# A change to a kernel

A Trainium2 kernel in raw Bass. Each change is traced through the code before it is run; then its result is given, and at the end why.

## The inputs

The reference program's inputs, by name, type and shape:

~~~text
x: float32 [32, 64, 128]
ctx_1024: float32 [32, 128, 128]
L0_xattn_ln_l_w: float32 [128]
L0_xattn_ln_l_b: float32 [128]
L0_xattn_ln_c_w: float32 [128]
L0_xattn_ln_c_b: float32 [128]
L0_xattn_Wq: float32 [128, 1024]
L0_xattn_Wkv: float32 [128, 2048]
L0_xattn_Wo: float32 [1024, 128]
L0_xattn_bo: float32 [128]
L0_attn_wq: float32 [128, 1024]
L0_attn_wk: float32 [128, 1024]
L0_attn_wv: float32 [128, 1024]
L0_attn_wo: float32 [1024, 128]
L0_attn_proj: float32 [64, 64]
L0_attn_w1: float32 [128, 512]
L0_attn_b1: float32 [512]
L0_attn_w2: float32 [512, 128]
L0_attn_b2: float32 [128]
L0_attn_g1: float32 [128]
L0_attn_beta1: float32 [128]
L0_attn_g2: float32 [128]
L0_attn_beta2: float32 [128]
L0_ffn_gate_w: float32 [8, 128]
L0_ffn_gate_b: float32 [8]
L0_ffn_expert_bias: float32 [8]
L0_ffn_w1: float32 [8, 128, 512]
L0_ffn_b1: float32 [8, 512]
L0_ffn_w2: float32 [8, 512, 128]
L0_ffn_b2: float32 [8, 128]
~~~

## The kernel

This version passes the check below. Parts that the changes do not touch are left out, as marked.

~~~python
import concourse.bass as bass
from concourse import mybir
from contextlib import ExitStack
NB, NL, D = 32, 64, 128
NC = 128
H, DH = 16, 64
INNER = H * DH
FF = 512
NE = 8
P = 128
NG = NB // 2
BG = NB // NG
LAG = 4
NT = NB * NL // P
RING = 4
NS = -(-(NT + NE - 1) // RING) * RING
REC = 2 * D + 1
NOBODY = 2 * NB * NL - 1
# ... lines 19 to 21 left out
class Banks:
# ... lines 23 to 25 left out
        self.before = dict.fromkeys(self.uses, before) if isinstance(before, int) else before
    def bank(self, chunk):
        return self.place[chunk][0]
    def count(self, chunk, g):
        bank, use = self.place[chunk]
# ... lines 31 to 34 left out
        last = {}
        for bank, uses in [self.place[chunk]] + [(self.place[c][0], self.place[c][1] + 1) for c in reads]:
            last[bank] = max(uses, last.get(bank, 0))
        return [(bank, g * self.uses[bank] + (self.before[bank] + uses)) for bank, uses in last.items()]
def perceiver_layer(nc, x, ctx, wts, out, slots):
    F32 = mybir.dt.float32
    F32R = mybir.dt.float32r
    U32 = mybir.dt.uint32
# ... lines 43 to 46 left out
    x_v = x.rearrange("b n d -> (b n) d").rearrange("(g p) d -> g p d", p=P)
# ... lines 48 to 61 left out
    with es:
        def sb(name, shape, dt=F32):
            return es.enter_context(nc.sbuf_tensor(name, shape, dt))
        def sem(name):
            return es.enter_context(nc.semaphore(name))
        ident = sb("ident", [P, P])
# ... lines 68 to 70 left out
        attn_weights = sb("attn_weights", [P, H * P + 4 * INNER])
        absorbed = attn_weights[:, 0:H * P].rearrange("p (h d) -> p h d", h=H)
        wo_x, wq_phi, wk_phi, wo_l = (
            attn_weights[:, H * P + n * INNER:H * P + (n + 1) * INNER] for n in range(4))
        wo_x, wo_l = (w.rearrange("p (c n) -> p c n", n=P) for w in (wo_x, wo_l))
# ... lines 76 to 83 stand in the diff
        ctx_in = sb("ctx_in", [P, BG, D])
        z_in = sb("z_in", [P, 1 + BG, D])
        lat_t = sb("lat_t", [P, P])
        ctx_t = sb("ctx_t", [P, BG * NC])
        ctx_hi, ctx_lo = (sb(f"ctx_{part}", [P, BG * NC], F32R) for part in ("hi", "lo"))
        t_hi, t_lo = (sb(f"t_{part}", [P, H, P], F32R) for part in ("hi", "lo"))
        clipped = sb("clipped", [P, 2, 512])
        probs = sb("probs", [P, BG, H * NL])
        v_x = sb("v_x", [P, BG, H, DH + 1])
        o_x = sb("o_x", [P, INNER])
        ot_x = sb("ot_x", [P, INNER])
# ... lines 95 to 102 left out
        v_l = sb("v_l", [P, H, DH + 1])
        a_t = sb("a_t", [P, 2, 8, NL])
        o_l = sb("o_l", [P, INNER])
        ot_l = sb("ot_l", [P, INNER])
# ... lines 107 to 109 left out
        f_t = sb("f_t", [P, P])
        g_t = sb("g_t", [P, 4, P])
        f_sum = sb("f_sum", [P, D])
# ... lines 113 to 121 stand in the diff
        expert_m8 = sb("expert_m8", [P, NE])
        thresholds = sb("thresholds", [P, NT])
        tile_no = sb("tile_no", [P, NS])
        earlier_expert = sb("earlier_expert", [P, NE, NE])
        earlier_row = sb("earlier_row", [P, P])
        ones = sb("ones", [P, P])
        iota_e = sb("iota_e", [P, NE])
        tile_ends = sb("tile_ends", [1, NS, NE])
        work = [sb(f"work{n}", [P, NT * NE]) for n in range(4)]
        chosen = sb("chosen", [P, NT, NE])
# ... lines 132 to 137 left out
        empty_record = sb("empty_record", [P, REC])
# ... lines 139 to 146 left out
        e_b2 = sb("e_b2", [P, NE * D])
# ... lines 148 to 165 left out
        den_l = sb("den_l", [P, 2, 4])
        rden_x, rden_l = sb("rden_x", [P, 2, 4]), sb("rden_l", [P, 2, 4])
        ps = [es.enter_context(nc.psum_tensor(f"bank{n}", [P, 512], F32)) for n in range(8)]
# ... lines 169 to 188 stand in the diff
        in_step, x_step, l_step = sem("in_step"), sem("x_step"), sem("l_step")
        var_in_ready, rstd_in_ready = sem("var_in_ready"), sem("rstd_in_ready")
        var_x1_ready, rstd_x1_ready = sem("var_x1_ready"), sem("rstd_x1_ready")
# ... lines 192 to 202 left out
        empty_ready = sem("empty_ready")
        routing_consts = sem("routing_consts")
# ... lines 205 to 209 left out
        z_loaded = [sem(f"z_loaded{r}") for r in range(RING)]
        rest_loaded = [sem(f"rest_loaded{r}") for r in range(RING)]
# ... lines 212 to 226 stand in the diff
                step(*pairs(s))
        def on(g, work, *args):
# ... lines 229 to 237 left out
            tiles(NS // RING - 1, False, True)
        @block.sync
# ... lines 240 to 264 stand in the diff
            for n in range(8):
                sp.wait_ge(bank_filled[n], 2)
            sp.dma_start(e_w2[:], wts["e_w2"].rearrange("e f d -> (e f) d").rearrange("(k p) d -> p k d", p=P))\
              .then_inc(e_w2_loaded, 16)
            sp.dma_start(e_w1[:], wts["e_w1"].rearrange("e d f -> d e f")).then_inc(e_w1_loaded, 16)
            sp.wait_ge(slots_written, 16 * NT)
            for stage in (XB, LB):
                sp.wait_ge(bank_filled[stage.bank("out")], stage.count("out", NG - 1) + 1)
            for r in range(RING):
                sp.dma_start(slot_z[:, r, :], slots_v[r, :, 0:D]).then_inc(z_loaded[r], 16)
                sp.dma_start(slot_rest[:, r, :], slots_v[r, :, D:REC]).then_inc(rest_loaded[r], 16)
            with sp.Fori(1, NS // RING) as i:
                for r in range(RING):
                    bank = E.bank(("z", r))
                    sp.wait_ge(bank_filled[bank], E.count(("z", r), i - 1) + 1)
                    sp.dma_start(slot_z[:, r, :], slots_v[RING * i + r, :, 0:D]).then_inc(z_loaded[r], 16)
                    sp.wait_ge(rest_loaded[r], 16 * i)
                    sp.dma_start(slot_rest[:, RING * i + r, :], slots_v[RING * i + r, :, D:REC])\
                      .then_inc(rest_loaded[r], 16)
            for r in range(RING):
                sp.wait_ge(tokens_written[r], 16 * (NS // RING))
# ... lines 286 to 321 stand in the diff
                for bank, count in stage.needs(name, reads, g):
                    pe.wait_ge(bank_drained[bank], count)
                bank = stage.bank(name)
                return ps[bank], bank_filled[bank]
            def in_sbuf(stage, names, g):
# ... lines 327 to 329 left out
                for bank, name in counts.items():
                    pe.wait_ge(bank_drained[bank], stage.count(name, g) + 1)
# ... lines 332 to 348 left out
            def x_t(g, k):
                bank, filled = chunk(XF, ("t", k), g, ["lat"] if k == 0 else [])
                for m in range(4):
                    last = mm(bank[:, m * P:(m + 1) * P], absorbed[:, 4 * k + m, :], lat_t[:],
                              start=True, stop=True)
                last.then_inc(filled, 1)
            def x_scores(g, b, c):
                bank, filled = chunk(XF, ("S", b, c), g, ["ctx", ("t", 2 * c), ("t", 2 * c + 1)])
                pe.wait_ge(ctx_split, g + 1)
                split_product(bank, [part[:, b * NC:(b + 1) * NC] for part in (ctx_hi, ctx_lo)],
                              [part[:, 8 * c:8 * c + 8, b * NL:(b + 1) * NL] for part in (t_hi, t_lo)])\
# ... lines 360 to 365 stand in the diff
                bank, filled = chunk(XB, ("heads", q), g)
                if q == 0:
                    pe.wait_ge(probs_ready, g * (2 * BG) + 2 * BG)
                    in_sbuf(XF, [("V", 0, 0), ("V", 0, 1), ("V", 1, 0), ("V", 1, 1)], g)
                for m in range(4):
                    h = 4 * q + m
                    for b in range(BG):
                        last = mm(bank[b * NL:(b + 1) * NL, m * (DH + 1):(m + 1) * (DH + 1)],
                                  probs[:, b, h * NL:(h + 1) * NL], v_x[:, b, h, :],
                                  start=True, stop=True)
                last.then_inc(filled, 1)
            def turn(g, stage, o, c):
                bank, filled = chunk(stage, ("T", c), g, [("heads", 2 * c), ("heads", 2 * c + 1)])
                for m in range(4):
                    last = nc.tensor.transpose(bank[:, m * P:(m + 1) * P],
                                               o[:, (4 * c + m) * P:(4 * c + m + 1) * P], ident[:])
# ... lines 382 to 387 stand in the diff
                last.then_inc(filled, 1)
            def l_inputs(g):
                turn_inputs(LF, "h", g, [h_z[:]], h_z_ready)
            def l_qk(g, k):
                bank, filled = chunk(LF, ("qk", k), g, ["h"] if k == 0 else [])
                w = wq_phi if k < 2 else wk_phi
                for m in range(4):
                    c = 4 * (k % 2) + m
                    last = mm(bank[:, m * P:(m + 1) * P], w[:, c * P:(c + 1) * P], h_t[:],
                              start=True, stop=True)
# ... lines 398 to 403 stand in the diff
            def l_scores(g):
                banks = [chunk(LF, ("A", par), g, [("qk", k) for k in range(4)]) for par in range(2)]
                waits_alone()
                last = {}
                for c in range(8):
                    for b, par in ((0, 0), (1, 1), (0, 1), (1, 0)):
                        rows = slice(par * DH, (par + 1) * DH)
                        tok = slice(b * NL, (b + 1) * NL)
                        last[par] = mm(banks[par][0][tok, c * NL:(c + 1) * NL], k_t[rows, c, tok], q_t[rows, c, tok],
                                       start=True, stop=True)
                for par in range(2):
                    last[par].then_inc(banks[par][1], 1)
            def l_av(g, part):
# ... lines 417 to 421 left out
                for m in range(4):
                    for b, half in ((0, 0), (1, 1), (0, 1), (1, 0)):
                        rows = slice(b * NL, (b + 1) * NL)
# ... lines 425 to 431 left out
            def f_up(g):
                bank, filled = chunk(F, "w1", g, ["h"])
                for c in range(4):
                    last = mm(bank[:, c * P:(c + 1) * P], w1[:, c * P:(c + 1) * P], f_t[:],
                              start=True, stop=True)
                last.then_inc(filled, 1)
            def f_down(g):
                bank, filled = chunk(F, "w2", g, ["w1"])
                for c in range(4):
                    last = mm(bank[:, 0:D], g_t[:, c, :], w2[:, c, :], start=(c == 0), stop=(c == 3))
                last.then_inc(filled, 1)
            def r_inputs(g):
                turn_inputs(F, "zr", g, [z_r[:]], z_r_ready)
# ... lines 445 to 451 stand in the diff
                on(lf, l_inputs)
# ... lines 453 to 467 stand in the diff
                on(lb, turn, LB, o_l, 0)
                on(xf, x_scores, 0, 0)
                on(lb, turn, LB, o_l, 1)
                on(xf, x_values, 0, 0)
                on(lf, l_values, 0)
                on(xb, turn, XB, o_x, 0)
                on(lb, out_projection, LB, ot_l, wo_l)
                on(xf, x_values, 0, 1)
                on(xb, turn, XB, o_x, 1)
                on(xf, x_scores, 0, 1)
                on(f, f_down)
                on(lf, l_scores)
                on(xb, out_projection, XB, ot_x, wo_x)
                on(xf, x_scores, 1, 0)
                on(xf, x_values, 1, 0)
                on(lf, l_values, 1)
                on(f, r_inputs)
                on(xf, x_scores, 1, 1)
                on(xf, x_values, 1, 1)
                on(f, r_gate)
# ... lines 488 to 492 left out
            mm(bank[:, NT * NE:2 * NT * NE], ones[:], flat, start=True, stop=True).then_inc(filled, 1)
            def e_z(i, r):
                pe.wait_ge(z_loaded[r], 16 * i + 16)
                bank, filled = chunk(E, ("z", r), i)
                nc.tensor.transpose(bank[:, 0:P], slot_z[:, r, :], ident[:]).then_inc(filled, 1)
# ... lines 498 to 528 left out
            pe.wait_ge(experts_known, 1)
            pe.wait_ge(e_w2_loaded, 16)
# ... lines 531 to 555 stand in the diff
                return ps[bank], bank_drained[bank]
            def taken(stage, name, g):
                act.wait_ge(bank_drained[stage.bank(name)], stage.count(name, g) + 1)
            def copy_out(stage, name, g, dst, src=lambda bank: bank[:]):
                bank, drained = filled(stage, name, g)
                nc.scalar.activation(dst, src(bank), ACT.Copy).then_inc(drained, 1)
            def x_context(g):
                bank, drained = filled(XF, "ctx", g)
                for dst in (ctx_t, ctx_hi):
# ... lines 565 to 567 left out
            def x_t(g, k):
                bank, _ = filled(XF, ("t", k), g)
                nc.scalar.activation(t_hi[:, 4 * k:4 * k + 4, :], bank[:].rearrange("p (m t) -> p m t", m=4),
                                     ACT.Copy).then_inc(t_hi_ready, 1)
# ... lines 572 to 597 left out
            def f_gelu(g):
                bank, drained = filled(F, "w1", g)
                for c in range(4):
                    last = nc.scalar.activation(g_t[:, c, :], bank[:, c * P:(c + 1) * P], ACT.Gelu,
                                                bias=cols[:, 8 + c:9 + c])
# ... lines 603 to 613 stand in the diff
                on(xf, x_values, 0, 0)
                on(lf, l_values, 0)
                on(xb, x_turned, 0)
                on(f, f_gelu)
                on(xb, x_turned, 1)
                on(xf, x_values, 0, 1)
                on(xf, x_exp, 0, 1)
                on(xf, x_exp, 1, 0)
                on(xf, x_values, 1, 0)
                on(lf, l_values, 1)
                on(xf, x_exp, 1, 1)
                on(xf, x_values, 1, 1)
# ... lines 626 to 632 left out
            def e_first(i, r, expert):
                if not (isinstance(i, int) and i == 0 and r < 2):
                    bank = E.bank(("z", r))
                    act.wait_ge(bank_filled[bank], E.count(("z", r), i) + 1)
                nc.scalar.activation(w1_now[:, r % 2, :], e_w1[:, expert, :], ACT.Copy).then_inc(w1_now_ready, 1)
# ... lines 638 to 651 left out
        def _(dve):
# ... lines 653 to 657 left out
            V.memset(minus_half[:], -0.5).then_inc(consts_ready, 1)
            def waits_alone():
                dve.sem_inc(dve_waits_passed, 1)
# ... lines 661 to 669 left out
            def filled(stage, name, g):
                bank = stage.bank(name)
                dve.wait_ge(bank_filled[bank], stage.count(name, g) + 1)
                return ps[bank], bank_drained[bank]
            def taken(stage, name, g):
                dve.wait_ge(bank_drained[stage.bank(name)], stage.count(name, g) + 1)
            def var_once(dst, var):
                return V.tensor_scalar(dst, var, EPS, None, ALU.add)
            def var_twice(dst, var):
# ... lines 679 to 687 stand in the diff
                waits_alone()
                V.bn_stats(st_in[:, 0, :], state[:, g, :])
# ... lines 690 to 698 left out
            def in_normalise(g):
                if not (isinstance(g, int) and g == 0):
                    dve.wait_ge(bank_filled[XF.bank("ctx")], XF.count("ctx", g - 1) + 1)
# ... lines 702 to 711 left out
            def x_t_low(g, k):
                bank, drained = filled(XF, ("t", k), g)
                dve.wait_ge(t_hi_ready, g * 4 + (k + 1))
                V.tensor_tensor(t_lo[:, 4 * k:4 * k + 4, :], bank[:].rearrange("p (m t) -> p m t", m=4),
                                t_hi[:, 4 * k:4 * k + 4, :].bitcast(F32), ALU.subtract).then_inc(drained, 1)
# ... lines 717 to 729 left out
            def l_mask(g, par):
                bank, drained = filled(LF, ("A", par), g)
                V.tensor_tensor(a_t[:, par, :, :], bank[:].rearrange("p (c t) -> p c t", t=NL),
                                causal[:].unsqueeze(1).to_broadcast([P, 8, NL]), ALU.mult).then_inc(drained, 1)
            def divide_heads(g, stage, q, dst, own, eps=None):
# ... lines 735 to 741 left out
                else:
                    own.land(g, V.reciprocal(r, heads[:, :, DH]))
                V.tensor_tensor(dst[:, q * 256:(q + 1) * 256].rearrange("p (h e) -> p h e", e=DH),
                                heads[:, :, 0:DH], r.unsqueeze(2).to_broadcast([P, 4, DH]),
                                ALU.mult).then_inc(drained, 1)
            def row_stats(g, src, st, mv, own):
                waits_alone()
                own.land(g, V.bn_stats(st[:], src))
# ... lines 750 to 755 stand in the diff
                V.tensor_tensor(zf[:], bank[:, 0:D], records[:, g, 0:D], ALU.add).then_inc(drained, 1)
                taken(LB, "out", g)
# ... lines 758 to 762 left out
            def x_finish(g):
                bank, drained = filled(XB, "out", g)
                dve.wait_ge(bo_added, g + 1)
                V.tensor_tensor(state[:, g, :], bank[:, 0:D], x_plus_bo[:], ALU.add).then_inc(drained, 1)
# ... lines 767 to 770 left out
            def x_normalise(g):
                dve.wait_ge(rstd_x1_ready, g + 1)
                normalise(records[:, g, 0:D], state[:, g, :], mv_x1, rstd_x1[:, 0:1])
                normalise(h_z[:], state[:, g, :], mv_x1, rstd_x1[:, 1:2]).then_inc(h_z_ready, 1)
            def f_finish(g):
# ... lines 776 to 780 left out
                row_stats(g, records[:, g, D:2 * D], st_r, mv_r, of_f)
                var_once(var_r[:], mv_r[:, 1:2]).then_inc(var_r_ready, 1)
            def r_normalise(g):
                dve.wait_ge(rstd_r_ready, g + 1)
                normalise(records[:, g, 0:D], records[:, g, D:2 * D], mv_r, rstd_r[:, 0:1])
                normalise(z_r[:], records[:, g, D:2 * D], mv_r, rstd_r[:, 0:1]).then_inc(z_r_ready, 1)
            def r_turned(g):
                bank, drained = filled(F, "zr", g)
                V.tensor_copy(zr_t[:], bank[:, 0:P]).then_inc(drained, 1)
# ... lines 790 to 815 stand in the diff
                on(xf, x_clip, 0, 1)
                on(lf, l_mask, 0)
                on(lb, l_normalise)
                on(f, f_finish)
                on(xb, x_finish)
                on(f, r_normalise)
                on(xf, x_clip, 1, 0)
                on(lf, l_mask, 1)
                on(xb, x_normalise)
                on(f, r_turned)
                on(gi, in_normalise)
# ... lines 827 to 855 stand in the diff
                of_route.land(0, instruction)
            def by_tile(tile):
                return tile[:].rearrange("p (t e) -> p t e", e=NE)
            def over_tiles(row):
                return row.unsqueeze(1).to_broadcast([P, NT, NE])
            w = [by_tile(t) for t in work]
            taken(F, "gate", NG - 1)
# ... lines 863 to 887 left out
            V.tensor_tensor(b, bank[:, 0:NT * NE].rearrange("p (t e) -> p t e", e=NE), a, ALU.add).then_inc(drained, 1)
# ... lines 889 to 909 left out
            def e_relu(i, r, expert):
                bank, drained = filled(E, ("hB", r), i)
                for m in range(2):
                    b1 = gate_b1_t[:, bass.ds(expert * 4 + (NE + 2 + m), 1)]
                    last = V.tensor_scalar(hid_t[:, r % 2, 2 + m, :], bank[:, m * P:(m + 1) * P], b1, 0.0,
# ... lines 915 to 920 stand in the diff
                V.tensor_copy(token_no[:, r:r + 1], slot_rest[:, RING * i + r, D:].bitcast(U32))
                V.tensor_tensor(x2_b2[:, r % 2, :], slot_rest[:, RING * i + r, 0:D], e_b2[:, bass.ds(expert * D, D)],
# ... lines 923 to 944 left out
        @block.gpsimd
        def _(pool):
# ... lines 947 to 957 stand in the diff
                G.affine_select(out=part, in_=part, compare_op=ALU.is_ge, fill=0.0, base=0,
                                pattern=[[1, NL]], channel_multiplier=-1).then_inc(causal_half, 1)
# ... lines 960 to 995 stand in the diff
                taken(XF, "ctx", g)
                G.tensor_tensor(ctx_lo[:], ctx_t[:], ctx_hi[:].bitcast(F32), ALU.subtract).then_inc(ctx_split, 1)
            def l_split(g):
                taken(LF, "h", g)
                pool.sem_inc(pool_waits_passed, 1)
                G.tensor_copy(h_hi[:], h_t[:]).then_inc(h_hi_ready, 1)
                pool.wait_ge(h_hi_ready, g + 1)
                G.tensor_tensor(h_lo[:], h_t[:], h_hi[:].bitcast(F32), ALU.subtract).then_inc(h_split, 1)
            def add_b2(g):
                taken(LB, "out", g)
                if not (isinstance(g, int) and g == 0):
                    taken(F, "w2", g - 1)
                G.tensor_tensor(zf_b2[:], zf[:], b2_row[:], ALU.add).then_inc(b2_added, 1)
# ... lines 1009 to 1011 left out
                power(var_r[:], rstd_r[:], var_r_ready, rstd_r_ready, g, 1)
            def rstd_of_z(g):
# ... lines 1014 to 1020 stand in the diff
                on(gi, rstd_of_in)
                on(lb, rstd_of_z)
# ... lines 1023 to 1029 stand in the diff
            pool.wait_ge(z_r_ready, NG)
            for t in range(NT):
                pool.indirect_dma_start(slots, bass.IndirectOffsetOnAxis(ap=slot_of[:, t:t + 1], axis=0),
                                        records[:, t, :], None).then_inc(slots_written, 16)
            def tiles(i, first, last):
                for r in range(RING):
                    pool.wait_ge(bank_drained[E.bank(("y", r))], E.count(("y", r), i) + 1)
                    pool.sem_inc(pool_waits_passed, 1)
# ... lines 1038 to 1042 left out
_WEIGHTS = {
# ... lines 1044 to 1051 left out
def kernel(**inputs):
# ... lines 1053 to 1063 left out
    wts = {short: dram(name) for short, name in _WEIGHTS.items()}
# ... lines 1065 to 1069 left out
~~~

## The check

Each version is built for the chip and then run in the instruction-level simulator with its race detector on. The run must end, and the outputs must be finite and agree with the reference within bounds. A version can fail by a data race, a semaphore race, a deadlock, NaN or inf, wrong values, a read of memory that it has not written, or a refusal by the build. The simulator fills memory that was never written with NaN and refuses most reads of bytes that still belong to an earlier tile.

## Change 1, to the kernel above

~~~diff
--- before.py
+++ after.py
@@ -76,8 +76,7 @@
         wv_hi, wv_lo = (sb(f"wv_{part}", [P, 2, INNER], F32R) for part in ("hi", "lo"))
         w1 = sb("w1", [P, FF])
         w2 = sb("w2", [P, 4, P])
-        proj2 = sb("proj2", [P, DH])
-        cols = sb("cols", [P, 12])
+        proj_diag = sb("proj_diag", [P, P])
         bo_row = sb("bo_row", [P, D])
         b2_row = sb("b2_row", [P, D])
         state = sb("state", [P, NB // 2, D])
@@ -113,9 +112,9 @@
         records = sb("records", [P, NT, REC])
         z_r = sb("z_r", [P, D])
         zr_t = sb("zr_t", [P, P])
-        gate_in = sb("gate_in", [NE, D])
-        b1_in = sb("b1_in", [NE * 4, P])
-        gate_b1_t = sb("gate_b1_t", [P, NE + NE * 4])
+        rows_in = sb("rows_in", [NE + NE * 4 + 12, P])
+        rows_t = sb("rows_t", [P, NE + NE * 4 + 12])
+        gate_b1_t, cols = rows_t[:, 0:NE + NE * 4], rows_t[:, NE + NE * 4:]
         gate_b_row = sb("gate_b_row", [P, NE])
         expert_bias_row = sb("expert_bias_row", [P, NE])
         logits = sb("logits", [P, NT, NE])
@@ -169,20 +168,26 @@
         raw = {n: e_w1[:, 2 * k:2 * k + 2, :].rearrange("p a b -> p (a b)")
                for k, n in enumerate(("Wq", "Wk", "wq", "wk"))}
         raw_t = {n: e_w2[:, 8 * k:8 * k + 8, :] for k, n in enumerate(("Wq", "Wk", "wq", "wk"))}
-        wv_raw = probs
+        wv_raw = {"x": ot_x, "l": ot_l}
+        turn_bank = {("Wq", 0): 0, ("Wq", 1): 1, ("Wk", 0): 2, ("Wk", 1): 7,
+                     ("wq", 0): 3, ("wq", 1): 4, ("wk", 0): 5, ("wk", 1): 6}
+        absorbed_bank = {(0, 0): 0, (0, 1): 1, (1, 0): 2, (1, 1): 7}
         bank_filled = [sem(f"bank_filled{n}") for n in range(8)]
         bank_drained = [sem(f"bank_drained{n}") for n in range(8)]
         ident_zeroed = sem("ident_zeroed")
         causal_half = sem("causal_half")
         consts_ready = sem("consts_ready")
         rows_loaded = sem("rows_loaded")
-        raw_loaded = sem("raw_loaded")
-        weights_loaded = sem("weights_loaded")
+        raw_x_loaded, raw_l_loaded = sem("raw_x_loaded"), sem("raw_l_loaded")
+        wv_loaded = {"x": sem("wv_x_loaded"), "l": sem("wv_l_loaded")}
+        weights_loaded, e_b2_loaded = sem("weights_loaded"), sem("e_b2_loaded")
+        wv_hi_ready = sem("wv_hi_ready")
+        proj_zeroed, proj_loaded = sem("proj_zeroed"), sem("proj_loaded")
         wv_split, ctx_split, h_split = sem("wv_split"), sem("ctx_split"), sem("h_split")
         t_hi_ready, h_hi_ready = sem("t_hi_ready"), sem("h_hi_ready")
         table_in = sem("table_in")
-        cols_loaded = sem("cols_loaded")
-        x_first_loaded, x_loaded = sem("x_first_loaded"), sem("x_loaded")
+        small_loaded, rows_ready = sem("small_loaded"), sem("rows_ready")
+        x_first_loaded, x_second_loaded, x_loaded = sem("x_first_loaded"), sem("x_second_loaded"), sem("x_loaded")
         ctx_loaded = sem("ctx_loaded")
         pe_waits_passed, dve_waits_passed = sem("pe_waits_passed"), sem("dve_waits_passed")
         pool_waits_passed = sem("pool_waits_passed")
@@ -212,15 +217,14 @@
         w1_now_ready = sem("w1_now_ready")
         b2_ready = sem("b2_ready")
         tokens_written = [sem(f"tokens_written{r}") for r in range(RING)]
-        RAW = ("Wq", "Wk", "wq", "wk")
-        NRAW, NWTS, NCOLS, NROWS = 8, 6, 12, 5
+        NWTS, NSMALL, NROWS = 4, 11, 4
         block = es.enter_context(nc.Block())
         def steps(engine, step):
             def pairs(s):
                 return [s - lag if 0 <= s - lag < NG else None for lag in range(LAG + 1)] \
                     + [s + 1 if s + 1 < NG else None]
             for s in range(LAG):
-                step(*pairs(s))
+                step(*pairs(s), prep=s)
             with engine.Fori(LAG, NG - 1) as s:
                 step(s, s - 1, s - 2, s - 3, s - 4, s + 1)
             for s in range(NG - 1, NG + LAG):
@@ -240,25 +244,26 @@
         def _(sp):
             sp.dma_start(state[:, 0, :], x_v[0]).then_inc(x_first_loaded, 16)
             sp.dma_start(ctx_in[:], ctx_v[0]).then_inc(ctx_loaded, 16)
-            sp.dma_start(raw["Wq"], wts["Wq"]).then_inc(raw_loaded, 16)
-            sp.dma_start(raw["Wk"], wts["Wkv"][:, 0:INNER]).then_inc(raw_loaded, 16)
-            sp.dma_start(raw["wq"], wts["wq"]).then_inc(raw_loaded, 16)
-            sp.dma_start(raw["wk"], wts["wk"]).then_inc(raw_loaded, 16)
+            sp.dma_start(raw["Wq"], wts["Wq"]).then_inc(raw_x_loaded, 16)
+            sp.dma_start(raw["Wk"], wts["Wkv"][:, 0:INNER]).then_inc(raw_x_loaded, 16)
+            sp.dma_start(wv_raw["x"][:], wts["Wkv"][:, INNER:2 * INNER]).then_inc(wv_loaded["x"], 16)
+            sp.dma_start(raw["wq"], wts["wq"]).then_inc(raw_l_loaded, 16)
+            sp.dma_start(raw["wk"], wts["wk"]).then_inc(raw_l_loaded, 16)
+            sp.wait_ge(proj_zeroed, 1)
             for half in range(2):
-                sp.dma_start(proj2[half * DH:(half + 1) * DH, :], wts["proj"]).then_inc(raw_loaded, 16)
-            sp.dma_start(gate_in[:], wts["gate_w"]).then_inc(raw_loaded, 16)
-            sp.dma_start(b1_in[:], wts["e_b1"].rearrange("e f -> (e f)").rearrange("(k p) -> k p", p=P))\
-              .then_inc(raw_loaded, 16)
-            sp.dma_start(wv_raw[:, 0, :], wts["Wkv"][:, INNER:2 * INNER]).then_inc(weights_loaded, 16)
+                part = slice(half * DH, (half + 1) * DH)
+                sp.dma_start(proj_diag[part, part], wts["proj"]).then_inc(proj_loaded, 16)
+            sp.dma_start(state[:, 1, :], x_v[1]).then_inc(x_second_loaded, 16)
             sp.dma_start(wo_x[:], wts["Wo"].rearrange("(c p) n -> p c n", p=P)).then_inc(weights_loaded, 16)
-            sp.dma_start(wv_raw[:, 1, :], wts["wv"]).then_inc(weights_loaded, 16)
+            sp.dma_start(wv_raw["l"][:], wts["wv"]).then_inc(wv_loaded["l"], 16)
+            sp.dma_start(state[:, 2:, :], x_v[2:NG].rearrange("g p d -> p g d")).then_inc(x_loaded, 16)
             sp.dma_start(wo_l[:], wts["wo"].rearrange("(c p) n -> p c n", p=P)).then_inc(weights_loaded, 16)
             sp.dma_start(w1[:], wts["w1"]).then_inc(weights_loaded, 16)
             sp.dma_start(w2[:], wts["w2"].rearrange("(c p) n -> p c n", p=P)).then_inc(weights_loaded, 16)
-            sp.dma_start(state[:, 1:, :], x_v[1:NG].rearrange("g p d -> p g d")).then_inc(x_loaded, 16)
             with sp.Fori(1, NG) as g:
                 sp.wait_ge(z_in_ready, g)
                 sp.dma_start(ctx_in[:], ctx_v[g]).then_inc(ctx_loaded, 16)
+            sp.dma_start(e_b2[:], wts["e_b2"].rearrange("e d -> (e d)").partition_broadcast(P)).then_inc(e_b2_loaded, 16)
             sp.wait_ge(empty_ready, 3)
             sp.dma_start(slots_v.rearrange("n p c -> p n c"),
                          empty_record[:].unsqueeze(1).to_broadcast([P, NS, REC])).then_inc(slots_emptied, 16)
@@ -286,36 +291,50 @@
         @block.tensor
         def _(pe):
             mm = nc.tensor.matmul
+            def turn_weights(name, half):
+                bank = turn_bank[name, half]
+                for m in range(4):
+                    c = 4 * half + m
+                    last = nc.tensor.transpose(ps[bank][:, m * P:(m + 1) * P], raw[name][:, c * P:(c + 1) * P], ident[:])
+                last.then_inc(bank_filled[bank], 1)
+            def absorb(group):
+                for m in range(4):
+                    c = 4 * group + m
+                    for par in range(2):
+                        rows = slice(par * DH, (par + 1) * DH)
+                        bank = absorbed_bank[group, par]
+                        last = mm(ps[bank][:, m * P:(m + 1) * P], raw_t["Wq"][rows, c, :], raw_t["Wk"][rows, c, :],
+                                  start=True, stop=True)
+                        if m == 3:
+                            last.then_inc(bank_filled[bank], 1)
+            def turn_local(name):
+                pe.wait_ge(raw_l_loaded, 16 * 2)
+                for half in range(2):
+                    turn_weights(name, half)
+            def project_local(name, half):
+                bank = turn_bank[name, half]
+                pe.wait_ge(proj_loaded, 16 * 2)
+                for n in range(2):
+                    pe.wait_ge(bank_drained[turn_bank[name, n]], 1)
+                for m in range(4):
+                    last = mm(ps[bank][:, m * P:(m + 1) * P], raw_t[name][:, 4 * half + m, :], proj_diag[:],
+                              start=True, stop=True)
+                last.then_inc(bank_filled[bank], 1)
             pe.wait_ge(consts_ready, 2)
-            pe.wait_ge(raw_loaded, 16 * NRAW)
-            for n in range(8):
-                for m in range(4):
-                    c = 4 * (n % 2) + m
-                    last = nc.tensor.transpose(ps[n][:, m * P:(m + 1) * P],
-                                               raw[RAW[n // 2]][:, c * P:(c + 1) * P], ident[:])
-                last.then_inc(bank_filled[n], 1)
-            for n in range(8):
-                pe.wait_ge(bank_drained[n], 1)
-            for n in range(8):
-                par = slice((n % 2) * DH, (n % 2 + 1) * DH)
-                if n < 4:
-                    for m in range(4):
-                        c = 4 * (n // 2) + m
-                        last = mm(ps[n][:, m * P:(m + 1) * P], raw_t["Wq"][par, c, :],
-                                  raw_t["Wk"][par, c, :], start=True, stop=True)
-                else:
-                    for c in range(8):
-                        last = mm(ps[n][:, c * DH:(c + 1) * DH], raw_t[RAW[n // 2]][par, c, :],
-                                  proj2[par, :], start=True, stop=True)
-                last.then_inc(bank_filled[n], 1)
-            pe.wait_ge(bank_drained[7], 2)
-            nc.tensor.transpose(ps[7][:, 0:NE], gate_in[:], ident[0:NE, 0:NE])
-            nc.tensor.transpose(ps[7][:, NE:NE + 4 * NE], b1_in[:], ident[0:4 * NE, 0:4 * NE])\
-              .then_inc(bank_filled[7], 1)
-            for n in range(8):
-                pe.wait_ge(bank_drained[n], 3 if n == 7 else 2)
-            pe.wait_ge(weights_loaded, 16 * NWTS)
-            pe.wait_ge(wv_split, 2)
+            pe.wait_ge(small_loaded, 16 * NSMALL)
+            nc.tensor.transpose(ps[7][:, 0:rows_in.shape[0]], rows_in[:], ident[0:rows_in.shape[0], 0:rows_in.shape[0]])\
+                .then_inc(bank_filled[7], 1)
+            pe.wait_ge(raw_x_loaded, 16 * 2)
+            pe.wait_ge(bank_drained[7], 1)
+            for name in ("Wq", "Wk"):
+                for half in range(2):
+                    turn_weights(name, half)
+            for bank in (0, 1, 2, 7):
+                pe.wait_ge(bank_drained[bank], 2 if bank == 7 else 1)
+            for group in range(2):
+                absorb(group)
+            for bank in (0, 1, 2, 7):
+                pe.wait_ge(bank_drained[bank], 3 if bank == 7 else 2)
             def waits_alone():
                 pe.sem_inc(pe_waits_passed, 1)
             def chunk(stage, name, g, reads=()):
@@ -360,6 +379,8 @@
                     .then_inc(filled, 1)
             def x_values(g, b, c):
                 bank, filled = chunk(XF, ("V", b, c), g)
+                if isinstance(g, int) and g == 0:
+                    pe.wait_ge(wv_split, 1)
                 split_product(bank, [part[:, b * NC:(b + 1) * NC] for part in (ctx_hi, ctx_lo)],
                               [part[:, 0, c * 512:(c + 1) * 512] for part in (wv_hi, wv_lo)]).then_inc(filled, 1)
             def x_pv(g, q):
@@ -382,6 +403,8 @@
                 last.then_inc(filled, 1)
             def out_projection(g, stage, ot, wo):
                 bank, filled = chunk(stage, "out", g, [("T", 0), ("T", 1)])
+                if isinstance(g, int) and g == 0:
+                    pe.wait_ge(weights_loaded, 16 * NWTS)
                 for c in range(8):
                     last = mm(bank[:, 0:D], ot[:, c * P:(c + 1) * P], wo[:, c, :],
                               start=(c == 0), stop=(c == 7))
@@ -398,6 +421,8 @@
                 last.then_inc(filled, 1)
             def l_values(g, c):
                 bank, filled = chunk(LF, ("v", c), g)
+                if isinstance(g, int) and g == 0:
+                    pe.wait_ge(wv_split, 2)
                 pe.wait_ge(h_split, g + 1)
                 split_product(bank, (h_hi[:], h_lo[:]),
                               [part[:, 1, c * 512:(c + 1) * 512] for part in (wv_hi, wv_lo)]).then_inc(filled, 1)
@@ -445,7 +470,7 @@
             def r_gate(g):
                 bank, filled = chunk(F, "gate", g, ["zr"])
                 mm(bank[:, 0:NE], zr_t[:], gate_b1_t[:, 0:NE], start=True, stop=True).then_inc(filled, 1)
-            def step(xf, xb, lf, lb, f, gi):
+            def step(xf, xb, lf, lb, f, gi, prep=None):
                 on(lb, l_av, 0)
                 on(xf, x_latents)
                 on(f, f_inputs)
@@ -453,15 +478,25 @@
                 on(xb, x_pv, 0)
                 on(xf, x_context)
                 on(xf, x_t, 0)
+                if prep == 0:
+                    turn_local("wq")
                 on(lf, l_qk, 0)
                 on(xb, x_pv, 1)
                 on(xf, x_t, 1)
+                if prep == 0:
+                    turn_local("wk")
                 on(lf, l_qk, 1)
                 on(lb, l_av, 1)
                 on(xf, x_t, 2)
+                if prep == 0:
+                    project_local("wq", 0)
+                    project_local("wq", 1)
                 on(lf, l_qk, 2)
                 on(xb, x_pv, 2)
                 on(xf, x_t, 3)
+                if prep == 0:
+                    project_local("wk", 0)
+                    project_local("wk", 1)
                 on(lf, l_qk, 3)
                 on(f, f_up)
                 on(xb, x_pv, 3)
@@ -531,25 +566,40 @@
             tile_steps(pe, tiles)
         @block.scalar
         def _(act):
+            act.dma_start(rows_in[0:NE, :], wts["gate_w"]).then_inc(small_loaded, 16)
+            act.dma_start(rows_in[NE:5 * NE, :], wts["e_b1"].rearrange("e f -> (e f)").rearrange("(k p) -> k p", p=P))\
+               .then_inc(small_loaded, 16)
             for n, name in enumerate(["ln_l_w", "ln_l_b", "ln_c_w", "ln_c_b", "g1", "beta1", "g2", "beta2"]):
-                act.dma_start(cols[:, n:n + 1], wts[name].rearrange("(p a) -> p a", a=1)).then_inc(cols_loaded, 16)
-            for c in range(4):
-                act.dma_start(cols[:, 8 + c:9 + c], wts["b1"][c * P:(c + 1) * P].rearrange("(p a) -> p a", a=1))\
-                   .then_inc(cols_loaded, 16)
-            for n in range(0, 8, 2):
-                act.wait_ge(bank_filled[n], 1)
-                nc.scalar.activation(raw_t[RAW[n // 2]][:, 0:4, :], ps[n][:].rearrange("p (c m) -> p c m", m=P),
-                                     ACT.Copy).then_inc(bank_drained[n], 1)
-            for n in range(0, 8, 2):
-                act.wait_ge(bank_filled[n], 2)
-                if n < 4:
-                    dst = absorbed[:, 8 * (n // 2):8 * (n // 2) + 8:2, :]
-                    src = ps[n][:].rearrange("p (c m) -> p c m", m=P)
-                else:
-                    dst = (wq_phi if n == 4 else wk_phi)[:].rearrange("p (c h e) -> p c h e", h=2, e=DH)[:, :, 0, :]
-                    src = ps[n][:].rearrange("p (c e) -> p c e", e=DH)
-                nc.scalar.activation(dst, src, ACT.Copy).then_inc(bank_drained[n], 1)
-            act.wait_ge(cols_loaded, 16 * NCOLS)
+                act.dma_start(rows_in[5 * NE + n:5 * NE + n + 1, :], wts[name].rearrange("(a p) -> a p", a=1))\
+                   .then_inc(small_loaded, 16)
+            act.dma_start(rows_in[5 * NE + 8:5 * NE + 12, :], wts["b1"].rearrange("(c p) -> c p", p=P))\
+               .then_inc(small_loaded, 16)
+            def weights_turned(name, half, count):
+                bank = turn_bank[name, half]
+                act.wait_ge(bank_filled[bank], count)
+                nc.scalar.activation(raw_t[name][:, 4 * half:4 * half + 4, :],
+                                     ps[bank][:].rearrange("p (c m) -> p c m", m=P), ACT.Copy)\
+                    .then_inc(bank_drained[bank], 1)
+            def absorbed_heads(group, par, count):
+                bank = absorbed_bank[group, par]
+                act.wait_ge(bank_filled[bank], count)
+                nc.scalar.activation(absorbed[:, 8 * group + par:8 * group + 8:2, :],
+                                     ps[bank][:].rearrange("p (c m) -> p c m", m=P), ACT.Copy)\
+                    .then_inc(bank_drained[bank], 1)
+            def local_projected(name, half):
+                bank = turn_bank[name, half]
+                act.wait_ge(bank_filled[bank], 2)
+                w = {"wq": wq_phi, "wk": wk_phi}[name]
+                nc.scalar.activation(w[:, half * 512:(half + 1) * 512], ps[bank][:], ACT.Copy)\
+                    .then_inc(bank_drained[bank], 1)
+            def values_high(part, slot):
+                act.wait_ge(wv_loaded[part], 16)
+                nc.scalar.activation(wv_hi[:, slot, :], wv_raw[part][:], ACT.Copy).then_inc(wv_hi_ready, 1)
+            weights_turned("Wq", 0, 1)
+            weights_turned("Wk", 0, 1)
+            absorbed_heads(0, 0, 2)
+            absorbed_heads(1, 0, 2)
+            act.wait_ge(rows_ready, 1)
             def filled(stage, name, g):
                 bank = stage.bank(name)
                 act.wait_ge(bank_filled[bank], stage.count(name, g) + 1)
@@ -603,11 +653,18 @@
                 last.then_inc(drained, 1)
                 nc.scalar.activation(exp_of_zero[:], zero[:], ACT.Exp).then_inc(table_in, 1)
                 act.wait_ge(table_in, g + 1)
-            def step(xf, xb, lf, lb, f, gi):
+            def step(xf, xb, lf, lb, f, gi, prep=None):
                 on(xf, x_context)
                 for k in range(4):
                     on(xf, x_t, k)
                     on(lf, l_exp, k)
+                    if prep == 0:
+                        (lambda: values_high("x", 0), lambda: weights_turned("wq", 0, 1),
+                         lambda: weights_turned("wk", 0, 1), lambda: local_projected("wq", 0))[k]()
+                if prep == 0:
+                    local_projected("wk", 0)
+                if prep == 1:
+                    values_high("l", 1)
                 on(lb, l_turned, 0)
                 on(lb, l_turned, 1)
                 on(xf, x_exp, 0, 0)
@@ -679,9 +736,28 @@
                 return V.tensor_scalar(dst, var, 1.0 + EPS, EPS * EPS, ALU.mult, ALU.add)
             def normalise(dst, src, mv, rstd):
                 return V.tensor_scalar(dst, src, mv[:, 0:1], rstd, ALU.subtract, ALU.mult)
+            def weights_turned(name, half, count):
+                bank = turn_bank[name, half]
+                dve.wait_ge(bank_filled[bank], count)
+                V.tensor_copy(raw_t[name][:, 4 * half:4 * half + 4, :],
+                              ps[bank][:].rearrange("p (c m) -> p c m", m=P)).then_inc(bank_drained[bank], 1)
+            def absorbed_heads(group, par, count):
+                bank = absorbed_bank[group, par]
+                dve.wait_ge(bank_filled[bank], count)
+                V.tensor_copy(absorbed[:, 8 * group + par:8 * group + 8:2, :],
+                              ps[bank][:].rearrange("p (c m) -> p c m", m=P)).then_inc(bank_drained[bank], 1)
+            def local_projected(name, half):
+                bank = turn_bank[name, half]
+                dve.wait_ge(bank_filled[bank], 2)
+                w = {"wq": wq_phi, "wk": wk_phi}[name]
+                V.tensor_copy(w[:, half * 512:(half + 1) * 512], ps[bank][:]).then_inc(bank_drained[bank], 1)
+            def values_low(part, slot):
+                dve.wait_ge(wv_hi_ready, slot + 1)
+                V.tensor_tensor(wv_lo[:, slot, :], wv_raw[part][:], wv_hi[:, slot, :].bitcast(F32), ALU.subtract)\
+                    .then_inc(wv_split, 1)
             def in_stats(g):
-                if isinstance(g, int) and g == 0:
-                    dve.wait_ge(x_first_loaded, 16)
+                if isinstance(g, int) and g < 2:
+                    dve.wait_ge((x_first_loaded, x_second_loaded)[g], 16)
                 else:
                     dve.wait_ge(x_loaded, 16)
                 dve.wait_ge(ctx_loaded, 16 * g + 16)
@@ -750,6 +826,8 @@
                 waits_alone()
                 own.land(g, V.bn_aggr(mv[:], st[:]))
             def l_finish(g):
+                if isinstance(g, int) and g == 0:
+                    dve.wait_ge(rows_loaded, 16 * NROWS)
                 bank, drained = filled(LB, "out", g)
                 if not (isinstance(g, int) and g == 0):
                     dve.wait_ge(b2_added, g)
@@ -790,26 +868,38 @@
             def r_logits(g):
                 bank, drained = filled(F, "gate", g)
                 V.tensor_tensor(logits[:, g, :], bank[:, 0:NE], gate_b_row[:], ALU.add).then_inc(drained, 1)
-            def step(xf, xb, lf, lb, f, gi):
+            def step(xf, xb, lf, lb, f, gi, prep=None):
                 on(xf, affine_out, XF, "lat", lat_t, 0)
                 on(lf, affine_out, LF, "h", h_t, 4)
                 on(lb, divide_heads, LB, 0, o_l, of_l, 1e-6)
                 on(xb, divide_heads, XB, 0, o_x, of_x)
                 on(lb, divide_heads, LB, 2, o_l, of_l, 1e-6)
                 on(xf, x_t_low, 0)
+                if prep == 0:
+                    values_low("x", 0)
+                if prep == 1:
+                    values_low("l", 1)
                 on(f, affine_out, F, "h", f_t, 6)
                 on(xb, divide_heads, XB, 1, o_x, of_x)
                 on(lf, l_phi, 0)
                 on(xf, x_t_low, 1)
+                if prep == 0:
+                    weights_turned("wq", 1, 1)
                 on(lf, l_phi, 1)
                 on(lb, divide_heads, LB, 1, o_l, of_l, 1e-6)
                 on(xf, x_t_low, 2)
+                if prep == 0:
+                    weights_turned("wk", 1, 1)
                 on(lb, divide_heads, LB, 3, o_l, of_l, 1e-6)
                 on(lf, l_phi, 2)
                 on(xb, divide_heads, XB, 2, o_x, of_x)
                 on(xf, x_t_low, 3)
+                if prep == 0:
+                    local_projected("wq", 1)
                 on(lf, l_phi, 3)
                 on(xf, x_clip, 0, 0)
+                if prep == 0:
+                    local_projected("wk", 1)
                 on(xb, divide_heads, XB, 3, o_x, of_x)
                 on(gi, in_stats)
                 on(lb, l_finish)
@@ -827,29 +917,16 @@
                 on(xf, x_clip, 1, 1)
                 on(f, r_logits)
             in_stats(0)
-            for n in range(1, 8, 2):
-                dve.wait_ge(bank_filled[n], 1)
-                V.tensor_copy(raw_t[RAW[n // 2]][:, 4:8, :],
-                              ps[n][:].rearrange("p (c m) -> p c m", m=P)).then_inc(bank_drained[n], 1)
+            dve.wait_ge(bank_filled[7], 1)
+            V.tensor_copy(rows_t[:], ps[7][:, 0:rows_in.shape[0]]).then_inc(bank_drained[7], 1)
+            dve.wait_ge(bank_drained[7], 1)
+            dve.sem_inc(rows_ready, 1)
             in_normalise(0)
-            for n in range(1, 8, 2):
-                dve.wait_ge(bank_filled[n], 2)
-                if n < 4:
-                    dst = absorbed[:, 8 * (n // 2) + 1:8 * (n // 2) + 8:2, :]
-                    src = ps[n][:].rearrange("p (c m) -> p c m", m=P)
-                else:
-                    dst = (wq_phi if n == 5 else wk_phi)[:].rearrange("p (c h e) -> p c h e", h=2, e=DH)[:, :, 1, :]
-                    src = ps[n][:].rearrange("p (c e) -> p c e", e=DH)
-                V.tensor_copy(dst, src).then_inc(bank_drained[n], 1)
-            dve.wait_ge(bank_filled[7], 3)
-            V.tensor_copy(gate_b1_t[:], ps[7][:, 0:5 * NE]).then_inc(bank_drained[7], 1)
-            dve.wait_ge(cols_loaded, 16 * NCOLS)
+            weights_turned("Wq", 1, 1)
+            weights_turned("Wk", 1, 2)
+            absorbed_heads(0, 1, 2)
+            absorbed_heads(1, 1, 3)
             dve.wait_ge(consts_ready, 2)
-            dve.wait_ge(rows_loaded, 16 * NROWS)
-            dve.wait_ge(weights_loaded, 16 * NWTS)
-            V.tensor_copy(wv_hi[:], wv_raw[:]).then_inc(wv_split, 1)
-            dve.wait_ge(wv_split, 1)
-            V.tensor_tensor(wv_lo[:], wv_raw[:], wv_hi[:].bitcast(F32), ALU.subtract).then_inc(wv_split, 1)
             steps(dve, step)
             of_route = Own(route_step, 1 << 30)
             def now(instruction):
@@ -915,6 +992,8 @@
                                            ALU.add, ALU.max)
                 last.then_inc(drained, 1)
             def e_finish(i, r, expert):
+                if isinstance(i, int) and (i, r) == (0, 0):
+                    dve.wait_ge(e_b2_loaded, 16)
                 dve.wait_ge(rest_loaded[r], 16 * i + 16)
                 if not (isinstance(i, int) and i == 0):
                     dve.wait_ge(tokens_written[r], 16 * i)
@@ -947,11 +1026,11 @@
             G = nc.gpsimd
             G.memset(ident[:], 0.0).then_inc(ident_zeroed, 1)
             G.memset(causal[:], 1.0).then_inc(ident_zeroed, 1)
+            G.memset(proj_diag[:], 0.0).then_inc(proj_zeroed, 1)
             pool.dma_start(bo_row[:], wts["bo"].partition_broadcast(P)).then_inc(rows_loaded, 16)
             pool.dma_start(b2_row[:], wts["b2"].partition_broadcast(P)).then_inc(rows_loaded, 16)
             pool.dma_start(gate_b_row[:], wts["gate_b"].partition_broadcast(P)).then_inc(rows_loaded, 16)
             pool.dma_start(expert_bias_row[:], wts["expert_bias"].partition_broadcast(P)).then_inc(rows_loaded, 16)
-            pool.dma_start(e_b2[:], wts["e_b2"].rearrange("e d -> (e d)").partition_broadcast(P)).then_inc(rows_loaded, 16)
             pool.wait_ge(ident_zeroed, 2)
             for half in range(2):
                 part = causal[half * NL:(half + 1) * NL, :]
@@ -960,36 +1039,19 @@
                 pool.wait_ge(causal_half, half + 1)
             G.affine_select(out=ident[:], in_=ident[:], compare_op=ALU.not_equal, fill=1.0, base=0,
                             pattern=[[-1, P]], channel_multiplier=1).then_inc(consts_ready, 1)
-            G.memset(empty_record[:], 0.0).then_inc(empty_ready, 1)
-            pool.wait_ge(empty_ready, 1)
-            G.iota(empty_record[:, 2 * D:REC].bitcast(U32), pattern=[[0, 1]], base=NOBODY,
-                   channel_multiplier=0).then_inc(empty_ready, 1)
-            pool.wait_ge(empty_ready, 2)
-            G.iota(records[:, :, 2 * D:REC].bitcast(U32), pattern=[[P, NT], [0, 1]], base=0, channel_multiplier=1)
-            for tile, start, stride in ((expert_m8, -NE, 1), (iota_e, 0, 1), (thresholds, 0, P), (tile_no, 0, 1)):
-                G.iota(tile[:], pattern=[[stride, tile.shape[1]]], base=start, channel_multiplier=0,
-                       allow_small_or_imprecise_dtypes=True)
-            G.memset(ones[:], 1.0)
-            G.memset(earlier_row[:], 1.0)
-            G.memset(earlier_expert[:], 1.0).then_inc(empty_ready, 1)
-            pool.wait_ge(empty_ready, 3)
-            G.affine_select(out=earlier_row[:], in_=earlier_row[:], compare_op=ALU.is_ge, fill=0.0, base=-1,
-                            pattern=[[1, P]], channel_multiplier=-1)
-            G.affine_select(out=earlier_expert[:], in_=earlier_expert[:], compare_op=ALU.is_ge, fill=0.0, base=-1,
-                            pattern=[[1, NE], [-1, NE]], channel_multiplier=0).then_inc(routing_consts, 1)
-            pool.wait_ge(routing_consts, 1)
-            pool.wait_ge(consts_ready, 2)
-            pool.wait_ge(rows_loaded, 16 * NROWS)
             def power(var, rstd, ready, powered, g, n):
                 pool.wait_ge(ready, g + 1)
                 G.tensor_tensor(rstd, var, minus_half[:, 0:n], ALU.pow).then_inc(powered, 1)
             def taken(stage, name, g):
                 pool.wait_ge(bank_drained[stage.bank(name)], stage.count(name, g) + 1)
             def add_bo(g):
-                if isinstance(g, int) and g == 0:
-                    pool.wait_ge(x_first_loaded, 16)
+                if isinstance(g, int) and g < 2:
+                    pool.wait_ge((x_first_loaded, x_second_loaded)[g], 16)
                 else:
                     pool.wait_ge(x_loaded, 16)
+                if isinstance(g, int) and g == 0:
+                    pool.wait_ge(rows_loaded, 16 * NROWS)
+                else:
                     taken(XB, "out", g - 1)
                 G.tensor_tensor(x_plus_bo[:], state[:, g, :], bo_row[:], ALU.add).then_inc(bo_added, 1)
             def x_context_low(g):
@@ -1014,7 +1076,7 @@
                 power(var_z[:], rstd_z[:], var_z_ready, rstd_z_ready, g, 1)
             def rstd_of_x1(g):
                 power(var_x1[:], rstd_x1[:], var_x1_ready, rstd_x1_ready, g, 2)
-            def step(xf, xb, lf, lb, f, gi):
+            def step(xf, xb, lf, lb, f, gi, prep=None):
                 on(xb, add_bo)
                 on(xf, x_context_low)
                 on(lf, l_split)
@@ -1023,7 +1085,26 @@
                 on(f, rstd_of_r)
                 on(lb, add_b2)
                 on(xb, rstd_of_x1)
+            pool.wait_ge(consts_ready, 2)
             rstd_of_in(0)
+            G.memset(empty_record[:], 0.0).then_inc(empty_ready, 1)
+            pool.wait_ge(empty_ready, 1)
+            G.iota(empty_record[:, 2 * D:REC].bitcast(U32), pattern=[[0, 1]], base=NOBODY,
+                   channel_multiplier=0).then_inc(empty_ready, 1)
+            pool.wait_ge(empty_ready, 2)
+            G.iota(records[:, :, 2 * D:REC].bitcast(U32), pattern=[[P, NT], [0, 1]], base=0, channel_multiplier=1)
+            for tile, start, stride in ((expert_m8, -NE, 1), (iota_e, 0, 1), (thresholds, 0, P), (tile_no, 0, 1)):
+                G.iota(tile[:], pattern=[[stride, tile.shape[1]]], base=start, channel_multiplier=0,
+                       allow_small_or_imprecise_dtypes=True)
+            G.memset(ones[:], 1.0)
+            G.memset(earlier_row[:], 1.0)
+            G.memset(earlier_expert[:], 1.0).then_inc(empty_ready, 1)
+            pool.wait_ge(empty_ready, 3)
+            G.affine_select(out=earlier_row[:], in_=earlier_row[:], compare_op=ALU.is_ge, fill=0.0, base=-1,
+                            pattern=[[1, P]], channel_multiplier=-1)
+            G.affine_select(out=earlier_expert[:], in_=earlier_expert[:], compare_op=ALU.is_ge, fill=0.0, base=-1,
+                            pattern=[[1, NE], [-1, NE]], channel_multiplier=0).then_inc(routing_consts, 1)
+            pool.wait_ge(routing_consts, 1)
             steps(pool, step)
             pool.wait_ge(slots_emptied, 16)
             pool.wait_ge(slots_known, 1)
~~~

### Trace

1. Hunks in order.
- `proj_diag` [P,P] replaces `proj2`; `rows_in` [52,P] and `rows_t` [P,52] hold gate weights, expert biases and `cols`.
- `wv_raw` moves from `probs` to `ot_x`/`ot_l`; the tables `turn_bank` and `absorbed_bank` and several semaphores are new; NWTS=4, NSMALL=11, NROWS=4; `steps` passes `prep=s`.
- SP: DMA order, split x loads, a later `e_b2`.
- PE: setup covers the cross part on banks 0, 1, 2, 7; the local part (banks 3 to 6) moves into step 0; new waits in `x_values`, `out_projection`, `l_values`.
- ACT: small loads, `values_high`, prep calls. DVE: `values_low`, prep calls, waits. Pool: `proj_diag` memset, constants after `rstd_of_in(0)`, new `add_bo` waits.

2. DMA counts. `small_loaded`: 2+8+1 = 11 increments of 16. `weights_loaded`: wo_x, wo_l, w1, w2 = 4. `rows_loaded`: bo, b2, gate_b, expert_bias = 4. `raw_x_loaded`, `raw_l_loaded` and `proj_loaded` get two each. All agree with their waits.

3. Small rows. 8+32+8+4 = 52 rows, so `cols` starts at column 40 and `cols[:, 8+c]` is a b1 row, as the gelu expects. PE transposes into bank 7 after `small_loaded`. DVE copies to `rows_t`, waits `bank_drained[7]` ≥ 1 and increments `rows_ready`, which ACT awaits. PE waits `bank_drained[7]` before it later reads `gate_b1_t`. Written before every read printed.

4. Does the set-up still leave the fill counts that the stages assume? Banks 0, 1, 2 get a turn and an absorb: 2. Bank 7 gets rows, Wk half 1 and absorb(1,1): 3. Banks 3 to 6 get a turn and a projection: 2. These equal the old totals (2, and 3 for bank 7). SP loads `e_w1`/`e_w2` over the raw weights after every bank reaches 2. Bank 7 reaches 2 before its absorb, but the second fill of bank 6 comes after PE waited `bank_drained[7]` ≥ 3. Ordered.

5. Projection algebra. `raw_t[name][:, c, :]` against a block-diagonal `proj_diag` gives the two heads of chunk c side by side, the old "(c h e)" layout. Pool zeroes `proj_diag` before `sp.wait_ge(proj_zeroed, 1)`, and PE waits `proj_loaded` 32.

6. Reuse of `ot_x` and `ot_l`. `x_turned` first writes `ot_x` at step 1. It follows PE's `turn`, and PE passed `wv_split` ≥ 1 in `x_values` at step 0, after `values_low("x", 0)`. `ot_l` is written at step 3, after `l_values(0)` waited `wv_split` ≥ 2. No race if those waits are reached.

7. x loads. `in_stats(1)` runs at step 0 with an integer g and waits `x_second_loaded`; `in_stats(2)` waits `x_loaded`. `add_bo(0)` waits `x_first_loaded` and `rows_loaded`; `add_bo(1)` takes the `else` and waits for out 0. `l_finish(0)` waits for the rows on DVE. `e_finish` at (0,0) waits `e_b2_loaded`. These close.

8. Step 0, where only xf=0 and gi=1 are live. DVE: x_t_low 0, `values_low("x", 0)` needing `wv_hi_ready` 1. ACT gives that right after its x_t 0, and PE issues x_t 0 first. PE: x_t 0, turn wq, x_t 1, turn wk, x_t 2, project wq. `project_local("wq", …)` needs ACT's wq half 0 (after ACT x_t 1) and DVE's wq half 1 (after x_t_low 1); both are reachable. `project_local("wk", …)` comes after x_t 3 and needs the two wk turns, which come after x_t 2 on each engine. No cycle.

9. Step 1 (xf=1, xb=0, gi=2). Orders:
- DVE: divide_heads XB 0, x_t_low(1,0), `values_low("l", 1)`, divide_heads XB 1, x_t_low(1,1), …
- ACT: x_t(1,0) to x_t(1,3) in the `k` loop, and only after it `if prep == 1: values_high("l", 1)`.
- PE: x_pv 0, x_t 0, x_pv 1, x_t 1, x_t 2, x_pv 2, x_t 3.

`values_low("l", 1)` waits `wv_hi_ready` ≥ 2. The first increment came at step 0; the second is this late `values_high`. Can ACT reach it while DVE stands still?

10. ACT x_t(1,3) waits for PE's fill of ("t",3). The ("t",k) banks are drained only by DVE, in `x_t_low` (`.then_inc(drained, 1)`); ACT's `x_t` discards the drained semaphore. While DVE stands at `values_low`, only t0 of this group is drained. PE can therefore fill t1, t2 and t3 only if none reuses the bank of t1 or t2, which takes three XF banks.

11. How many banks has XF? The placement lines are left out. XF's t chunks run in step 0 before the wq/wk projections are drained, and the wait in `needs` counts the set-up uses. A t chunk placed on banks 3 to 6 would wait on those drains, not yet produced, so the t chunks fit only 0, 1, 2, 7. `l_scores` holds ("A",0) and ("A",1) at once from different row halves; the Trainium skill's PSUM page says different row tiles may not access one bank together, so LF needs two banks. `l_av` has the same row-half interleave, so LB needs two as well. `count` is per stage (`g * self.uses[bank]`), so interleaved stages cannot share a bank. XF, XB and F then share four banks, at least one each: XF has at most two. The natural reading is XF {0,1}, XB {2}, LF and LB {3..6}, F {7}.

12. With two XF banks, two of t1, t2, t3 share a bank, so PE waits for `x_t_low(1,1)` or `x_t_low(1,2)`. Both stand behind `values_low("l", 1)` on DVE. If XB has one bank, a second chain exists: PE's x_pv 2, ahead of x_t 3, needs the drain of heads 1 by divide_heads XB 1, also behind it.

13. The cycle: DVE waits `wv_hi_ready` 2; ACT must first finish x_t(1,3); PE must first get a bank drained by DVE. No DMA or pool instruction increments `wv_hi_ready`. The engines stop in step 1 on every schedule, whatever the DMA timing.

14. Ranking: the wait cycle at step 1 is met first, and it is certain once XF has no three banks for t1 to t3. The placement lines are unseen, which leaves some doubt. No race or unwritten read was found earlier. The forecast is a deadlock in step 1, with DVE at `dve.wait_ge(wv_hi_ready, slot + 1)` for slot 1.

Verdict before the run: it deadlocks (chance of passing: 10 in 100).

### Result

The version deadlocked.

~~~text
DeadlockException: Deadlock detected!
simulate(): machine quiescent with 57 timeline(s) still parked — deadlock:
  core 0 I-2890: parked on SemWait { wait: SyncWait { sync_type: semaphore, id: 101, ant_name: Some("bank_filled1"), wait_mode: sem_ge_imm, wait_value: Some(12), wait_reg: None }, receive_overhead_ns: 8 }
  core 0 I-3819: parked on SemWait { wait: SyncWait { sync_type: semaphore, id: 126, ant_name: Some("wv_hi_ready"), wait_mode: sem_ge_imm, wait_value: Some(2), wait_reg: None }, receive_overhead_ns: 7 }
[cut]
~~~

## Trying a fix

Steps 9 to 13 of the trace found this cycle. `wv_hi_ready` ≥ 2 is DVE's wait in `values_low("l", 1)`; `bank_filled1` ≥ 12 is likely ACT's wait in `x_t(1, 3)`, ahead of `values_high("l", 1)`. The output is cut after these lines.

~~~diff
--- before.py
+++ after.py
@@ -662,8 +662,8 @@
                         (lambda: values_high("x", 0), lambda: weights_turned("wq", 0, 1),
                          lambda: weights_turned("wk", 0, 1), lambda: local_projected("wq", 0))[k]()
+                    if prep == 1 and k == 0:
+                        values_high("l", 1)
                 if prep == 0:
                     local_projected("wk", 0)
-                if prep == 1:
-                    values_high("l", 1)
                 on(lb, l_turned, 0)
                 on(lb, l_turned, 1)
~~~

ACT now supplies the second `wv_hi_ready` right after `x_t(1, 0)`, which needs nothing behind DVE's wait. `values_high` itself waits only for the load of `ot_l`, and SP issues that load after waiting only for `proj_zeroed`. Counts and buffers stay as they were, and `ot_l` is reused only at step 3. The remaining risk is a race or a second wait cycle in later steps that this deadlock hid. Chance of passing: 85 in 100.

The patched version passed the check.

The pass confirms that the cycle through `wv_hi_ready` is gone and that the check finds no second fault behind it; the patched version was not run on a chip. The patch cures the fault with the change's split of work kept. ACT's `x_t` 1 to 3 of step 1 now stand behind the load of `ot_l`. The call could also stand ahead of `on(xf, x_context)` in step 1, which was not tried.

## Why change 1 failed

The rule comes from the code: a counted increment must be reachable without any work that the waiting engine does after its wait. Before the change both halves of the split stood on DVE in the set-up, copy first and subtraction second, behind `weights_loaded`, so no step of another engine lay between them. A chip would hang too (not run): each engine has one instruction stream, and the Trainium skill's page on debugging hangs lists unsatisfiable waits as a cause.

The trace in hindsight. Steps 9, 10 and 13 decided it: the wait stands before the drains that ACT's loop needs through PE. The message confirms the wait, and the passing patch confirms that the late place of `values_high("l", 1)` closed the cycle.

Steps 11 and 12 rested on the placement lines left out; "XF {0,1}" was a guess. The result settles that the t chunks could not all be filled ahead of DVE, not the exact banks. The patched version leaves the lines of steps 2 to 8 as they were, and its pass shows that they hid no other fault the check sees.

To carry over. When paired producer and consumer calls are inserted into two engines' step bodies, check that the producer's position needs nothing the consumer's engine does after its wait, following bank drains through the third engine.
